# A change to a kernel

A Trainium2 kernel in raw Bass. Each change is traced through the code before it is run; then its result is given, and at the end why.

## The inputs

From the reference program:

~~~python
kernel_name = 'mk_hybrid_d1_jaxref_r4_7b71c8'
~~~

The reference program's inputs, by name, type and shape:

~~~text
L0_attn_a_x: float32 [8, 512, 256]
L0_attn_a_qkv_w: float32 [768, 256]
L0_attn_a_qkv_b: float32 [768]
L0_attn_a_out_w: float32 [256, 256]
L0_attn_a_out_b: float32 [256]
L0_attn_b_Wq: float32 [256, 256]
L0_attn_b_Wk: float32 [256, 256]
L0_attn_b_Wv: float32 [256, 256]
L0_attn_b_Wo: float32 [256, 256]
L0_ffn_Wq: float32 [256, 256]
L0_ffn_routers: float32 [255, 256]
L0_ffn_leaf_keys: float32 [256, 256]
L0_ffn_leaf_values: float32 [256, 256]
L0_ffn_Wout_w: float32 [256, 256]
L0_ffn_Wout_b: float32 [256]
~~~

## The kernel

This version passes the check below. Parts that the changes do not touch are left out, as marked.

~~~python
from contextlib import ExitStack
import numpy as np
import concourse.bass as bass
from concourse import mybir
F32 = mybir.dt.float32
BF16 = mybir.dt.bfloat16
ALU = mybir.AluOpType
ACT = mybir.ActivationFunctionType
AX_X = mybir.AxisListType.X
P = 128
BATCH, T, D = 8, 512, 256
HEADS = 16
DH = D // HEADS
PAIRS = DH // 2
TILES = T // P
KC = D // P
LEVELS = 8
LEAVES = 2 ** LEVELS
NODES = LEAVES - 1
EPS = 1e-5
THETA = 10000.0
SCALE = float(DH) ** -0.5
MASKED = -1e30
DMA = 16
GROUP = 4
GROUPS = HEADS // GROUP
COLS = 32
VALUE = DH + 1
QUERY_PARTS = (0, 0, 0, 1, 1, 2)
KEY_PARTS = (0, 1, 2, 0, 1, 0)
SPLITS = len(QUERY_PARTS)
SPLIT_ROWS = SPLITS * DH
SHIFT_ROW = SPLIT_ROWS
STACK_ROWS = SPLIT_ROWS + 1
STEPS = GROUPS * TILES
SLOTS = STEPS * GROUP
GROUP_SLOTS = SLOTS // GROUPS
LEAD = 24
SHIFT_LAG = 2
MIX_LAG = 8
OUT_LAG = MIX_LAG + 1
TURN_LAG = MIX_LAG + 4
RING = 4
SCORE_BANKS = 3
PHASES = 2 * BATCH
AHEAD = 3
FINISH_EARLY = (
# ... lines 48 to 54 left out
FINISH_LATE = (
# ... lines 56 to 62 left out
PREPARE_PLAIN = (
# ... lines 64 to 70 left out
PREPARE_CAUSAL = (
# ... lines 72 to 80 left out
PREPARE_FIRST = (
# ... lines 82 to 87 left out
FINISH_LAST = (
# ... lines 89 to 95 left out
LEAF_LEVELS = ((0, 1, 2, 3), (4, 5), (6,), (7,), (7,))
BANK_STEPS = ("turn_attended", "project_out", "turn_normed", "gates", "turn_leaves", "mix", "heads_k", "heads_q",
              "values")
PLAIN_DMAS, CAUSAL_DMAS = 2 * SPLITS, 4 * SPLITS
EVENTS = (
# ... lines 101 to 107 left out
def causal(n):
    return n >= PHASES - AHEAD or (n >= AHEAD and n % 2 == AHEAD % 2)
def element(n):
    if n >= PHASES - AHEAD:
        return n - PHASES + BATCH
    return n if n < AHEAD else (n - AHEAD) // 2 + (0 if causal(n) else AHEAD)
def alone(n):
    return n < 0 or n >= PHASES
def tiles(i, n):
    return range(2 * i, 2 * i + 2) if alone(n) else range(TILES)
def schedule(n):
    due = {}
    if n > 0:
        for slot, step, i in FINISH_EARLY if causal(n) and not (n + 1 < PHASES and causal(n + 1)) else FINISH_LATE:
            due.setdefault(slot, []).append((step, i, n - 1))
    for m in (n, n + 1):
        if 0 < m < PHASES:
            for slot, step, i in PREPARE_CAUSAL if causal(m) else PREPARE_PLAIN:
                if slot // SLOTS == n + 1 - m:
                    due.setdefault(slot % SLOTS, []).append((step, i, m))
    return due
def score_unit(n, slot):
    n, unit = n + (slot + LEAD) // SLOTS, (slot + LEAD) % SLOTS
    return n, unit, unit // 16, unit % 16 // TILES, unit % TILES
def score_bank(n, unit):
    return (unit + n % 2) % SCORE_BANKS
def units_since(n, unit):
    before = [(p, u) for p in (n - 1, n) for u in range(SLOTS) if (p, u) < (n, unit)]
    return next(i for i, (p, u) in enumerate(reversed(before)) if score_bank(p, u) == score_bank(n, unit))
def shift_due(n, unit):
    return unit % 16 == SHIFT_LAG and 16 < n * SLOTS + unit < PHASES * SLOTS + 16
def out_due(n, slot):
    if slot % GROUP_SLOTS == (GROUP_SLOTS - GROUP + TURN_LAG) % GROUP_SLOTS and (n > 0 or slot >= TURN_LAG):
        return (slot // GROUP_SLOTS - (1 if TURN_LAG >= GROUP else 0)) % GROUPS
    return None
def work_banks():
    uses = [(step, i, 0, -1) for step, i in PREPARE_FIRST if step in BANK_STEPS]
    for n in range(PHASES + 1):
        for slot in range(-LEAD if n == 0 else 0, SLOTS if n < PHASES else 0):
            if shift_due(*score_unit(n, slot)[:2]):
                uses.append(("turn_max", n, slot))
            if slot >= 0:
                if out_due(n, slot) is not None:
                    uses.append(("turn_out", n, slot))
                uses += [(step, i, m, n) for step, i, m in schedule(n).get(slot, ()) if step in BANK_STEPS]
    uses.append(("turn_out", PHASES, 0))
    uses += [(step, i, PHASES - 1, PHASES) for step, i in FINISH_LAST if step in BANK_STEPS]
    return {use: at % 2 for at, use in enumerate(uses)}
class Count:
    def __init__(self):
        self.n = dict.fromkeys(EVENTS, 0)
        self.last_read = {}
    def add(self, event, times=1):
        self.n[event] += times
    def some(self, event, back=0):
        return self.n[event] > back
    def of(self, event, back=0):
        return self.n[event] - back
    def next(self, event):
        self.add(event)
        return self.of(event)
def build(nc, x, w, out):
    with ExitStack() as ctx:
        def sb(name, shape, dt=F32):
            return ctx.enter_context(nc.sbuf_tensor(name, shape, dt))
        def bank(name, shape):
            return ctx.enter_context(nc.psum_tensor(name, shape, F32))
        def sem(name):
            return ctx.enter_context(nc.semaphore(name))
        weights = {k: sb(k, [P, KC, D]) for k in ("a_q", "a_k", "a_v", "a_o", "b_q", "b_k", "b_v", "b_o")}
        gate_w = sb("gate_w", [P, KC, D])
        leaf_w = sb("leaf_w", [P, KC, D])
        head_bias = {k: sb(k, [P, 2]) for k in ("a_q_bias", "a_k_bias")}
        wide_bias = {k: sb(k, [P, D]) for k in ("a_v_bias", "a_o_bias")}
        cosine = sb("cosine", [P, T])
        sine = sb("sine", [P, T])
        ident = sb("ident", [P, P])
        ident_b = sb("ident_b", [P, P], BF16)
        mask_b = sb("mask_b", [P, P], BF16)
        minus_half = sb("minus_half", [P, TILES])
        x_in = sb("x_in", [P, TILES, D])
        x_again = sb("x_again", [P, TILES, D])
        x_plain = sb("x_plain", [P, TILES, D])
        x_moved = sb("x_moved", [P, TILES, D])
        x_kept = sb("x_kept", [P, TILES, D])
        x_causal = sb("x_causal", [P, TILES, D])
        q_stack = [sb(f"q_stack{s}", [P, HEADS, T], BF16) for s in range(2)]
        k_stack = [sb(f"k_stack{s}", [P, HEADS, T], BF16) for s in range(2)]
        v_flat = [sb(f"v_ones{s}", [P, TILES * HEADS * VALUE + COLS - VALUE]) for s in range(2)]
        def values_of(s):
            return v_flat[s][:, 0:TILES * HEADS * VALUE].rearrange("p (t h d) -> p t h d", t=TILES, h=HEADS)
        turned_heads = sb("turned_heads", [P, KC, T])
        turned_block = sb("turned_block", [P, KC, T])
        attended = sb("attended", [P, TILES, D])
        parts = {k: [sb(f"{k}_part{i}", [P, 2, T], BF16) for i in range(3)] for k in "qk"}
        scratch = sb("scratch", [P, 5, 1024])
        probs = [sb(f"probs{i}", [P, GROUP, T]) for i in range(RING)]
        out_raw = [sb(f"out_raw{i}", [P, T]) for i in range(2)]
        neg_max = [sb(f"neg_max{i}", [P, TILES, GROUP], BF16) for i in range(2)]
        shift_rows = [sb(f"shift_rows{i}", [GROUP, T], BF16) for i in range(2)]
        inverse = sb("inverse", [P, TILES, GROUP])
        moments = sb("moments", [P, TILES, 6])
        spread = sb("spread", [P, TILES, 2])
        variance = sb("variance", [P, TILES])
        rstd = sb("rstd", [P, TILES])
        def tiles_of(i):
            return scratch[:, i, :].rearrange("p (t n) -> p t n", t=TILES)
        def halves_of(i):
            return scratch[:, i, :].rearrange("p (c n) -> p c n", c=2)
        def staged(i, n):
            room = (x_kept, x_causal)[i // 2][:, 2 * (i % 2):2 * (i % 2) + 2, :].rearrange("p t n -> p (t n)")
            return room[:, 0:KC * n].rearrange("p (k n) -> p k n", k=KC)
        normed_block, tanh_gates, leaf_probs = tiles_of(0), tiles_of(0), [tiles_of(1), tiles_of(2)]
        raw = dict(k=halves_of(0), q=halves_of(3))
        by_cos, by_sin = halves_of(1), halves_of(2)
        normed_heads = tiles_of(4)
        def rest_of(which, m):
            return halves_of(1) if which == "q" and not causal(m) else halves_of(4)
        ps_max = [bank(f"ps_max{i}", [P, T]) for i in range(SCORE_BANKS)]
        ps_key = [bank(f"ps_key{i}", [P, T]) for i in range(2)]
        ps_out = bank("ps_out", [P, T])
        ps_work = [bank(f"ps_work{i}", [P, T]) for i in range(2)]
        bank_of = {use: ps_work[i] for use, i in work_banks().items()}
        def by_tile(bank):
            return bank[:, :].rearrange("p (t n) -> p t n", t=2)
        def by_head(bank):
            return bank[:, :].rearrange("p (q j c) -> p q j c", q=TILES, j=GROUP)
        def as_rows(bank):
            return bank[0:GROUP, 0:T // 2].bitcast(BF16)
        on = {name: sem(name) for name in EVENTS}
        first_loaded = sem("first_loaded")
        fold_loaded = sem("fold_loaded")
        rest_loaded = sem("rest_loaded")
# ... lines 241 to 248 left out
        FIRST = ("a_k", "a_q", "a_v", "a_k_bias", "a_q_bias", "a_v_bias")
        FOLD = ("ffn_q", "routers", "leaf_values", "ffn_o", "ffn_bias")
        REST = ("a_o", "b_q", "b_k", "b_v", "b_o", "a_o_bias", "cosine", "sine")
        block = ctx.enter_context(nc.Block())
        def load_weight(eng, name, loaded):
            by_rows = lambda ap: ap.rearrange("(k p) n -> p k n", p=P)
            if name in weights:
                dst, src = weights[name][:, :, :], by_rows(w[name])
            elif name in head_bias:
                dst, src = head_bias[name][:, :], w[name]
            elif name in wide_bias:
                dst, src = wide_bias[name][:, :], w[name].partition_broadcast(P)
            elif name == "ffn_bias":
                dst, src = attended[:, 0, :], w[name].partition_broadcast(P)
            elif name in ("cosine", "sine"):
                dst, src = (cosine if name == "cosine" else sine)[:, :], w[name]
            else:
                at = FOLD.index(name)
                dst, src = staged(at, w[name].shape[1]), by_rows(w[name])
            eng.dma_start(dst, src).then_inc(loaded, DMA)
        def program(core, steps, opening, closing):
            def phase(n):
                due = schedule(n)
                for slot in range(SLOTS):
                    core(n, slot)
                    for step, i, m in due.get(slot, ()):
                        if step in steps:
                            steps[step](m, i, n, bank_of.get((step, i, m, n)))
# ... lines 277 to 286 left out
        def stream(m, n):
            if n >= m:
                return x_causal if causal(m) else x_plain
            return x_in if not causal(m) else x_moved if m < PHASES - 1 else x_plain
        def kept(m):
            return x_kept if m < PHASES - 2 else x_moved if m < PHASES - 1 else x_plain
        @block.sync
        def _(sp):
            count = Count()
            def one(tensor, e):
                return tensor[e].rearrange("(t p) d -> p t d", p=P)
            def load_x(m):
                if count.some("normed"):
                    sp.wait_ge(on["normed"], count.of("normed"))
                    sp.nop(nofuse=True)
                sp.dma_start(x_in[:, :, :], one(x, element(m))).then_inc(on["x_loaded"], DMA)
            def load_again(m):
                if count.some("x_ready"):
                    sp.wait_ge(on["x_ready"], count.of("x_ready"))
                    sp.nop(nofuse=True)
                sp.dma_start(x_again[:, :, :], one(x, element(m))).then_inc(on["x_again"], DMA)
            def core(n, slot):
                if slot == 0:
                    if n > 0:
                        count.add("keyed_full", SLOTS)
                    if n + 1 < PHASES and not causal(n + 1):
                        load_x(n + 1)
                if slot == 40 and not causal(n):
                    load_again(n)
            def stack(m, which, part):
                dst = (q_stack if which == "q" else k_stack)[m % 2]
                held = on["stacked0"] if m % 2 == 0 else on["stacked1"]
                for r, holds in enumerate(QUERY_PARTS if which == "q" else KEY_PARTS):
                    if holds == part and causal(m):
                        for c in range(2):
                            rows = slice(r + SPLITS * PAIRS * c, r + SPLITS * PAIRS * (c + 1), SPLITS)
                            sp.dma_start(dst[rows, :, :], parts[which][part][:, c, :]).then_inc(held, DMA)
                    elif holds == part:
                        sp.dma_start(dst[r:SPLIT_ROWS:SPLITS, :, :], parts[which][part][:, :, :]).then_inc(held, DMA)
            def stack_high(which):
                def step(m, i, n, bank):
                    count.add("high")
                    if i == 0:
                        return
                    if count.some("keyed_full"):
                        sp.wait_ge(on["keyed_full"], count.of("keyed_full"))
                        sp.nop(nofuse=True)
                    sp.wait_ge(on["high"], count.of("high"))
                    sp.nop(nofuse=True)
                    stack(m, which, 0)
                return step
            def stack_middle(which):
                def step(m, i, n, bank):
                    count.add("middle")
                    if i == 1:
                        sp.wait_ge(on["middle"], count.of("middle"))
                        sp.nop(nofuse=True)
                        stack(m, which, 1)
                return step
            def stack_low(which):
                def step(m, i, n, bank):
                    count.add("low")
                    if i == 1:
                        sp.wait_ge(on["low"], count.of("low"))
                        sp.nop(nofuse=True)
                        stack(m, which, 2)
                return step
            def normalize(m, i, n, bank):
                count.add("normed")
            def move():
                sp.wait_ge(on["x_ready"], count.of("x_ready"))
                sp.nop(nofuse=True)
                sp.wait_ge(on["normed"], count.of("normed"))
                sp.nop(nofuse=True)
                if count.some("kept"):
                    sp.wait_ge(on["kept"], count.of("kept") * DMA)
                    sp.nop(nofuse=True)
                sp.dma_start(x_moved[:, :, :], x_plain[:, :, :]).then_inc(on["moved"], DMA)
                count.add("moved")
            def keep():
                sp.wait_ge(on["x_ready"], count.of("x_ready"))
                sp.nop(nofuse=True)
                sp.wait_ge(on["moved"], count.of("moved") * DMA)
                sp.nop(nofuse=True)
                sp.dma_start(x_kept[:, :, :], x_moved[:, :, :]).then_inc(on["kept"], DMA)
                count.add("kept")
            def project_out(m, i, n, bank):
                count.add("x_ready")
                if i == 1 and causal(m) and n < PHASES - AHEAD:
                    keep()
                    move()
            def mix(m, i, n, bank):
# ... lines 379 to 383 left out
                if causal(m) and (i == 1 or alone(n)):
                    sp.wait_ge(on["x_ready"], count.of("x_ready"))
                    sp.nop(nofuse=True)
                    some = tiles(i, n)
                    sp.dma_start(one(out, element(m))[:, some[0]:some[-1] + 1, :],
                                 x_causal[:, some[0]:some[-1] + 1, :]).then_inc(on["stored"], DMA)
                    count.add("stored")
            def opening():
                pass
            sp.sem_inc(on["stored"], DMA)
            count.add("stored")
            load_x(0)
            for name in FIRST:
                load_weight(sp, name, first_loaded)
            for name in FOLD:
                load_weight(sp, name, fold_loaded)
            for name in REST:
                load_weight(sp, name, rest_loaded)
            program(core, dict(high_k=stack_high("k"), middle_k=stack_middle("k"),
                                          low_k=stack_low("k"), high_q=stack_high("q"),
                                          middle_q=stack_middle("q"), low_q=stack_low("q"),
                                          normalize=normalize, project_out=project_out, mix=mix),
                    opening, opening)
            sp.wait_ge(on["stored"], count.of("stored") * DMA)
        @block.gpsimd
        def _(pool):
            count = Count()
            for t in (ident, mask_b):
                pool.memset(t[:, :], 0.0).then_inc(zeroed, 1)
            pool.memset(minus_half[:, :], -0.5).then_inc(zeroed, 1)
            for s in range(2):
                pool.memset(v_flat[s][:, TILES * HEADS * VALUE:], 0.0).then_inc(zeroed, 1)
                pool.memset(values_of(s)[:, :, :, DH:VALUE], 1.0).then_inc(constants, 1)
            pool.wait_ge(zeroed, 5)
            pool.affine_select(out=ident[:, :], in_=ident[:, :], compare_op=ALU.not_equal, fill=1.0, base=0,
                               pattern=[[-1, P]], channel_multiplier=1).then_inc(constants, 1)
            pool.affine_select(out=mask_b[:, :], in_=mask_b[:, :], compare_op=ALU.is_ge, fill=MASKED, base=0,
                               pattern=[[-1, P]], channel_multiplier=1).then_inc(constants, 1)
            ones = parts["k"][2][0:HEADS, 0, :]
            pool.memset(ones, 1.0).then_inc(ones_made, 1)
            pool.wait_ge(ones_made, 1)
            for s in range(2):
                pool.dma_start(k_stack[s][SHIFT_ROW:STACK_ROWS, :, :], ones).then_inc(ones_set, DMA)
            def send_shift(n, slot):
                n, unit, g, _, _ = score_unit(n, slot)
                if not shift_due(n, unit):
                    return
                n, g = (n, g - 1) if g else (n - 1, GROUPS - 1)
                pool.wait_ge(on["shift_row"], count.next("shift_row"))
                pool.nop(nofuse=True)
                sent = on["shift_sent0"] if g % 2 == 0 else on["shift_sent1"]
                pool.dma_start(q_stack[n % 2][SHIFT_ROW:STACK_ROWS, GROUP * g:GROUP * (g + 1), :],
                               shift_rows[g % 2][:, :]).then_inc(sent, DMA)
            def core(n, slot):
                send_shift(n, slot)
                step, r = slot // 4, slot % 4
                if r == 3:
                    count.add("exp_done", GROUP)
                    if causal(n):
                        kb = step % TILES
                        tile = probs[step % RING][:, :, P * kb:P * kb + P]
                        pool.wait_ge(on["exp_done"], count.of("exp_done"))
                        pool.nop(nofuse=True)
                        pool.affine_select(out=tile, in_=tile, compare_op=ALU.is_ge, fill=0.0, base=0,
                                           pattern=[[0, GROUP], [1, P]], channel_multiplier=-1)\
                            .then_inc(on["causal_done"], 1)
            def add_bias(dst, i, bias):
                two = dst[:, 2 * i:2 * i + 2, :]
                row = wide_bias[bias][:, :].unsqueeze(1).broadcast_to([P, 2, D])
                pool.tensor_tensor(two, two, row, ALU.add).then_inc(on["biased"], 1)
            def bias_input(m, i, n, bank):
                if not causal(m):
                    if i == 0:
                        pool.wait_ge(on["x_again"], count.next("x_again") * DMA)
                        pool.nop(nofuse=True)
                    add_bias(x_again, i, "a_o_bias")
            def spread_step(m, i, n, bank):
                pool.wait_ge(on["variance"], count.next("variance"))
                pool.nop(nofuse=True)
                some = slice(tiles(i, n)[0], tiles(i, n)[-1] + 1)
                pool.tensor_tensor(rstd[:, some], variance[:, some], minus_half[:, some], ALU.pow)\
                    .then_inc(on["rstd"], 1)
            def normalize(m, i, n, bank):
                count.add("normed")
            def products(which):
                def step(m, i, n, bank):
                    if not causal(m):
                        return
                    c = i // 2
                    if i % 2 == 0:
                        pool.wait_ge(on["raw_ready"], count.next("raw_ready"))
                        pool.nop(nofuse=True)
                    if i == 0 and count.some("rotated"):
                        pool.wait_ge(on["rotated"], count.of("rotated"))
                        pool.nop(nofuse=True)
                    dst, factor = (by_sin, sine) if i % 2 else (by_cos, cosine)
                    pool.tensor_tensor(dst[:, c, :], raw[which][:, c, :], factor[:, :], ALU.mult)\
                        .then_inc(on["product_done"], 1)
                return step
            def heads(m, i, n, bank):
                if not causal(m):
                    count.add("raw_ready")
            def rotate(m, i, n, bank):
                if causal(m):
                    count.add("rotated")
            def low_part(which):
                def step(m, i, n, bank):
                    if m == 0 and which == "k" and i == 0:
                        pool.wait_ge(ones_set, 2 * DMA)
                    pool.wait_ge(on["middle"], count.next("middle"))
                    pool.nop(nofuse=True)
                    pool.tensor_tensor(parts[which][2][:, i, :], rest_of(which, m)[:, i, :], parts[which][1][:, i, :],
                                       ALU.subtract).then_inc(on["low"], 1)
                return step
            def opening():
                pool.wait_ge(rest_loaded, DMA * len(REST))
                for slot in range(-LEAD, 0):
                    send_shift(0, slot)
            def closing():
                pass
# ... lines 504 to 509 left out
        def _(act):
            count = Count()
            act.wait_ge(constants, 4)
            act.activation(ident_b[:, :], ident[:, :], ACT.Copy).then_inc(rounded, 1)
            act.wait_ge(first_loaded, DMA * len(FIRST))
            def core(n, slot):
                step, j = slot // GROUP, slot % GROUP
                kb = step % TILES
                q0 = P * kb if causal(n) else 0
                if j == 0:
                    if count.some("mixed_done", RING - 1):
                        act.wait_ge(on["mixed_done"], count.of("mixed_done", RING - 1))
                    count.add("mixed_done")
                act.wait_ge(on["keyed_full"], count.next("keyed_full"))
                act.activation(probs[step % RING][:, j, q0:T], ps_key[slot % 2][:, 0:T - q0], ACT.Exp,
                               scale=SCALE).then_inc(on["exp_done"], 1)
                ended = (GROUP_SLOTS - GROUP + OUT_LAG) % GROUP_SLOTS
                if slot % GROUP_SLOTS == ended and (n > 0 or slot >= GROUP_SLOTS):
                    copy_out((slot // GROUP_SLOTS - 1) % GROUPS, OUT_LAG // GROUP)
            def copy_out(g, begun):
                act.wait_ge(on["mixed_done"], count.of("mixed_done", begun))
                act.activation(out_raw[g % 2][:, :], ps_out[:, :], ACT.Copy).then_inc(on["out_ready"], 1)
            def opening():
                pass
            def closing():
                copy_out(GROUPS - 1, 0)
            def turn(m, i, n, bank):
                act.wait_ge(on["turned_full"], count.next("turned_full"))
                dst = turned_heads if n < m else turned_block
                act.activation(dst[:, :, 2 * P * i:2 * P * i + 2 * P],
                               bank[:, :].rearrange("p (k n) -> p k n", k=KC), ACT.Copy).then_inc(on["turned"], 1)
            def gates(m, i, n, bank):
                act.wait_ge(on["gates_full"], count.next("gates_full"))
                act.activation(tanh_gates[:, 2 * i:2 * i + 2, 0:NODES], by_tile(bank)[:, :, 0:NODES], ACT.Tanh,
                               scale=0.5).then_inc(on["gates"], 1)
            def heads(which):
                def step(m, i, n, bank):
                    act.wait_ge(on["heads_full"], count.next("heads_full"))
                    dst = raw[which][:, i, :]
                    if causal(m):
                        act.activation(dst, bank[:, :], ACT.Copy).then_inc(on["raw_ready"], 1)
                    else:
                        act.activation(dst, bank[:, :], ACT.Identity,
                                       bias=head_bias[f"a_{which}_bias"][:, i:i + 1]).then_inc(on["raw_ready"], 1)
                    count.add("raw_ready")
                return step
            def high_part(which):
                def step(m, i, n, bank):
                    if causal(m):
                        act.wait_ge(on["rotated"], count.next("rotated"))
                    else:
                        act.wait_ge(on["raw_ready"], count.of("raw_ready"))
                    act.activation(parts[which][0][:, i, :], raw[which][:, i, :], ACT.Copy).then_inc(on["high"], 1)
                return step
            def middle_part(which):
                def step(m, i, n, bank):
                    act.wait_ge(on["rest"], count.next("rest"))
                    act.activation(parts[which][1][:, i, :], rest_of(which, m)[:, i, :], ACT.Copy)\
                       .then_inc(on["middle"], 1)
                return step
            def values(m, i, n, bank):
                count.add("values_full")
                if causal(m):
                    act.wait_ge(on["values_full"], count.of("values_full"))
                    act.activation(values_of(m % 2)[:, 2 * i:2 * i + 2, :, 0:DH],
                                   by_tile(bank).rearrange("p t (h d) -> p t h d", h=HEADS), ACT.Copy)\
                       .then_inc(on["values_ready"], 1)
            program(core, dict(turn_attended=turn, turn_normed=turn, turn_leaves=turn, gates=gates,
                                           heads_k=heads("k"), heads_q=heads("q"), high_k=high_part("k"),
                                           high_q=high_part("q"), middle_k=middle_part("k"),
                                           middle_q=middle_part("q"), values=values), opening, closing)
        @block.vector
        def _(dve):
            count = Count()
            def largest(n, slot):
                at = n, slot
                n, unit, g, j, qt = score_unit(n, slot)
                if n < PHASES:
                    keys = P * (qt + 1) if causal(n) else T
                    dve.wait_ge(on["scores_full"], count.next("scores_full"))
                    dve.tensor_reduce(out=neg_max[g % 2][:, qt, j:j + 1], in_=ps_max[score_bank(n, unit)][:, 0:keys],
                                      axis=AX_X, op=ALU.max, negate=True).then_inc(on["max_done"], 1)
                if shift_due(n, unit):
                    h, bank = (g + 1) % 2, bank_of["turn_max", *at]
                    sent = on["shift_sent0"] if h == 0 else on["shift_sent1"]
                    dve.wait_ge(on["shift_full"], count.next("shift_full"))
                    if count.some(f"shift_sent{h}"):
                        dve.wait_ge(sent, count.of(f"shift_sent{h}") * DMA)
                    count.add(f"shift_sent{h}")
                    dve.tensor_copy(shift_rows[h][:, :], as_rows(bank)).then_inc(on["shift_row"], 1)
            def divide(g, bank):
                turned = by_head(bank)
                if count.some("attended"):
                    dve.wait_ge(on["attended"], count.of("attended"))
                count.add("attended")
                dve.wait_ge(on["out_turned"], count.next("out_turned"))
                dve.reciprocal(inverse[:, :, :], turned[:, :, :, DH]).then_inc(on["inverse_done"], 1)
                dve.wait_ge(on["inverse_done"], count.next("inverse_done"))
                dst = attended[:, :, GROUP * DH * g:GROUP * DH * (g + 1)].rearrange("p q (j d) -> p q j d", j=GROUP)
                dve.tensor_tensor(dst, turned[:, :, :, 0:DH],
                                  inverse[:, :, :].unsqueeze(3).broadcast_to([P, TILES, GROUP, DH]), ALU.mult)\
                   .then_inc(on["attended"], 1)
            def core(n, slot):
                largest(n, slot)
                if out_due(n, slot) is not None:
                    divide(out_due(n, slot), bank_of["turn_out", n, slot])
            def opening():
                dve.wait_ge(fold_loaded, DMA * len(FOLD))
                dve.wait_ge(fold_full, 1)
                for c in range(KC):
                    dve.tensor_copy(gate_w[:, c, 0:NODES], ps_max[c][:, 0:NODES]).then_inc(folded, 1)
                    dve.tensor_tensor(leaf_w[:, c, :], ps_key[c][:, 0:D], attended[:, 0, :], ALU.add)\
                       .then_inc(leaf_sum, 1)
                dve.wait_ge(leaf_sum, KC)
                dve.tensor_scalar(leaf_w[:, :, :], leaf_w[:, :, :], 2.0 ** -LEVELS, None, ALU.mult).then_inc(folded, 1)
                for slot in range(-LEAD, 0):
                    largest(0, slot)
            def closing():
                divide(GROUPS - 1, bank_of["turn_out", PHASES, 0])
            def add(m, i, bank, src):
                two = slice(2 * i, 2 * i + 2)
                dst = x_causal if causal(m) else x_plain
                dve.wait_ge(on["added_full"], count.next("added_full"))
                dve.tensor_tensor(dst[:, two, :], by_tile(bank), src[:, two, :], ALU.add).then_inc(on["x_ready"], 1)
                count.add("x_ready")
            def project_out(m, i, n, bank):
                if i == 0 and causal(m):
                    dve.wait_ge(on["kept"], count.of("kept") * DMA)
                    dve.wait_ge(on["stored"], count.next("stored") * DMA)
                elif not causal(m):
                    dve.wait_ge(on["biased"], count.next("biased"))
                    if i == 0 and count.some("moved"):
                        dve.wait_ge(on["moved"], count.of("moved") * DMA)
                add(m, i, bank, kept(m) if causal(m) else x_again)
                if i == 1 and causal(m) and n < PHASES - AHEAD:
                    count.add("kept")
                    count.add("moved")
            def mix(m, i, n, bank):
                add(m, i, bank, stream(m, n))
                if i == 1 and m < 2:
                    count.add("moved")
                    count.add("kept", m)
            def moments_step(m, i, n, bank):
                src = stream(m, n)
                if src is x_in and i == 0:
                    dve.wait_ge(on["x_loaded"], count.next("x_loaded") * DMA)
                elif src is x_moved and i == 0:
                    dve.wait_ge(on["moved"], count.of("moved") * DMA)
                elif n >= m or m == PHASES - 1:
                    dve.wait_ge(on["x_ready"], count.of("x_ready"))
                for t in (2 * i, 2 * i + 1):
                    last = dve.bn_stats(moments[:, t, :], src[:, t, :])
                last.then_inc(on["moments_done"], 1)
                count.add("moments_done")
            def spread_step(m, i, n, bank):
                dve.wait_ge(on["moments_done"], count.of("moments_done"))
                dve.nop(nofuse=True)
                some = tiles(i, n)
                for t in some:
                    last = dve.bn_aggr(spread[:, t, :], moments[:, t, :])
                last.then_inc(on["spread_done"], 1)
                dve.wait_ge(on["spread_done"], count.next("spread_done"))
                some = slice(some[0], some[-1] + 1)
                dve.tensor_scalar(variance[:, some], spread[:, some, 1], EPS, None, ALU.add)\
                   .then_inc(on["variance"], 1)
            def normalize(m, i, n, bank):
                src = stream(m, n)
                if i == 0 or alone(n):
                    dve.wait_ge(on["rstd"], count.next("rstd"))
# ... lines 679 to 684 left out
                for t in (2 * i, 2 * i + 1):
                    last = dve.tensor_scalar(dst[:, t, :], src[:, t, :], spread[:, t, 0:1], rstd[:, t:t + 1],
                                             ALU.subtract, ALU.mult)
                last.then_inc(on["normed"], 1)
            def leaves(m, i, n, bank):
                some, i = tiles(i // len(LEAF_LEVELS), n), i % len(LEAF_LEVELS)
# ... lines 691 to 695 left out
                for level in LEAF_LEVELS[i]:
# ... lines 697 to 701 left out
                    if level == 0:
                        dve.tensor_scalar(below[:, :, :, 0], gate, -1.0, 1.0, ALU.mult, ALU.add)
                        last = dve.tensor_scalar(below[:, :, :, 1], gate, 1.0, None, ALU.add)
                    else:
                        dve.wait_ge(on["level_done"], count.of("level_done"))
                        if left:
                            last = dve.scalar_tensor_tensor(out=below[:, :, :, 0], in0=gate, scalar=1.0, in1=above,
                                                            op0=ALU.subtract, op1=ALU.mult, reverse0=True)
                        if right:
                            last = dve.scalar_tensor_tensor(out=below[:, :, :, 1], in0=gate, scalar=1.0, in1=above,
                                                            op0=ALU.add, op1=ALU.mult)
                    last.then_inc(on["level_done"], 1)
                    count.add("level_done")
            def rotate(which):
                def step(m, i, n, bank):
                    if not causal(m):
                        return
                    if i == 0:
                        count.add("product_done", 4)
                        dve.wait_ge(on["product_done"], count.of("product_done"))
                        dve.tensor_tensor(raw[which][:, 0, :], by_cos[:, 0, :], by_sin[:, 1, :], ALU.subtract)\
                           .then_inc(on["rotated"], 1)
                    else:
                        dve.tensor_tensor(raw[which][:, 1, :], by_sin[:, 0, :], by_cos[:, 1, :], ALU.add)\
                           .then_inc(on["rotated"], 1)
                return step
            def rest_part(which):
                def step(m, i, n, bank):
                    dve.wait_ge(on["high"], count.next("high"))
                    if which == "q" and causal(m):
                        dve.wait_ge(on["low"], count.of("low"))
                    dve.tensor_tensor(rest_of(which, m)[:, i, :], raw[which][:, i, :], parts[which][0][:, i, :],
                                      ALU.subtract).then_inc(on["rest"], 1)
                    count.add("rest")
                return step
            def low_step(m, i, n, bank):
                count.add("low")
            def values(m, i, n, bank):
                dst = values_of(m % 2)[:, 2 * i:2 * i + 2, :, 0:DH]
                src = by_tile(bank).rearrange("p t (h d) -> p t h d", h=HEADS)
                if m == 0 and i == 0:
                    dve.wait_ge(first_loaded, DMA * len(FIRST))
                count.add("values_full")
                if not causal(m):
                    dve.wait_ge(on["values_full"], count.of("values_full"))
                    bias = wide_bias["a_v_bias"][:, :].rearrange("p (h d) -> p h d", h=HEADS).unsqueeze(1)
                    dve.tensor_tensor(dst, src, bias.broadcast_to([P, 2, HEADS, DH]), ALU.add)\
                       .then_inc(on["values_ready"], 1)
            program(core, dict(project_out=project_out, mix=mix, moments=moments_step, spread=spread_step,
                                           normalize=normalize, leaves=leaves, rotate_k=rotate("k"),
                                           rotate_q=rotate("q"), rest_k=rest_part("k"), rest_q=rest_part("q"),
                                           low_k=low_step, low_q=low_step, values=values),
                    opening, closing)
        @block.tensor
        def _(pe):
            count = Count()
            def take(bank, event):
                if bank.name in count.last_read:
                    read, n = count.last_read[bank.name]
                    pe.wait_ge(on[read], count.of(read, count.n[read] - n))
                count.add(event)
                count.last_read[bank.name] = event, count.n[event]
            pe.wait_ge(constants, 4)
            pe.wait_ge(rounded, 1)
            pe.wait_ge(first_loaded, DMA * len(FIRST))
            def scores(n, unit, g, j, qt):
                if unit == 0:
                    held = on["stacked0"] if n % 2 == 0 else on["stacked1"]
                    count.add(f"stacked{n % 2}", CAUSAL_DMAS if causal(n) else PLAIN_DMAS)
                    pe.wait_ge(held, count.of(f"stacked{n % 2}") * DMA)
                h = GROUP * g + j
                keys = P * (qt + 1) if causal(n) else T
                back = units_since(n, unit)
                if count.some("max_done", back):
                    pe.wait_ge(on["max_done"], count.of("max_done", back))
                count.add("max_done")
                dst = ps_max[score_bank(n, unit)]
                last = pe.matmul(dst[:, 0:keys], q_stack[n % 2][0:SPLIT_ROWS, h, P * qt:P * qt + P],
                                 k_stack[n % 2][0:SPLIT_ROWS, h, 0:keys], start=True, stop=not causal(n))
                if causal(n):
                    last = pe.matmul(dst[:, keys - P:keys], ident_b[:, :], mask_b[:, :], start=False, stop=True)
                last.then_inc(on["scores_full"], 1)
            def turn_max(g, begun, bank):
                pe.wait_ge(on["max_done"], count.of("max_done", begun))
                take(bank, "shift_row")
                for qt in range(TILES):
                    last = pe.transpose(as_rows(bank)[:, P * qt:P * qt + P], neg_max[g % 2][:, qt, :], ident_b[:, :])
                last.then_inc(on["shift_full"], 1)
            def ahead(n, slot):
                at = n, slot
                n, unit, g, j, qt = score_unit(n, slot)
                if n < PHASES:
                    scores(n, unit, g, j, qt)
                if shift_due(n, unit):
                    turn_max((g - 1) % GROUPS, SHIFT_LAG + 1 if n < PHASES else 0, bank_of["turn_max", *at])
            def by_key(n, slot):
                step, j = slot // GROUP, slot % GROUP
                g, kb = step // TILES, step % TILES
                q0 = P * kb if causal(n) else 0
                if kb == 0 and j == 0:
                    sent = on["shift_sent0"] if g % 2 == 0 else on["shift_sent1"]
                    pe.wait_ge(sent, count.next(f"shift_sent{g % 2}") * DMA)
                if count.some("exp_done", 1):
                    pe.wait_ge(on["exp_done"], count.of("exp_done", 1))
                count.add("exp_done")
                h = GROUP * g + j
                pe.matmul(ps_key[slot % 2][:, 0:T - q0], k_stack[n % 2][0:STACK_ROWS, h, P * kb:P * kb + P],
                          q_stack[n % 2][0:STACK_ROWS, h, q0:T], start=True, stop=True).then_inc(on["keyed_full"], 1)
            def mixed(n, step, begun):
                g, kb = step // TILES, step % TILES
                q0 = P * kb if causal(n) else 0
                if causal(n):
                    pe.wait_ge(on["causal_done"], count.next("causal_done"))
                else:
                    pe.wait_ge(on["exp_done"], count.of("exp_done", begun))
# ... lines 817 to 822 left out
                for j in range(GROUP):
                    at = VALUE * (HEADS * kb + GROUP * g + j)
                    last = pe.matmul(ps_out[COLS * j:COLS * j + COLS, q0:T], v_flat[n % 2][:, at:at + COLS],
                                     probs[step % RING][:, j, q0:T], start=(kb == 0), stop=(kb == TILES - 1),
                                     tile_position=(0, COLS * j))
                last.then_inc(on["mixed_done"], 1)
            def turn_out(g, bank):
                pe.wait_ge(on["out_ready"], count.of("out_ready"))
                take(bank, "attended")
                for qt in range(TILES):
                    last = pe.transpose(bank[:, P * qt:P * qt + P], out_raw[g % 2][:, P * qt:P * qt + P], ident[:, :])
                last.then_inc(on["out_turned"], 1)
            def core(n, slot):
                ahead(n, slot)
                if out_due(n, slot) is not None:
                    turn_out(out_due(n, slot), bank_of["turn_out", n, slot])
                by_key(n, slot)
                if slot % GROUP == MIX_LAG % GROUP:
                    step = (slot - MIX_LAG) // GROUP
                    if step >= 0:
                        mixed(n, step, MIX_LAG - GROUP + 1)
                    elif n > 0:
                        mixed(n - 1, step + STEPS, MIX_LAG - GROUP + 1)
            def opening():
                pe.wait_ge(fold_loaded, DMA * len(FOLD))
                for c in range(KC):
                    for k in range(KC):
                        pe.matmul(ps_max[c][:, 0:NODES], staged(0, D)[:, k, P * c:P * c + P], staged(1, NODES)[:, k, :],
                                  start=(k == 0), stop=(k == KC - 1))
                for c in range(KC):
                    for k in range(KC):
                        last = pe.matmul(ps_key[c][:, 0:D], staged(2, D)[:, k, P * c:P * c + P], staged(3, D)[:, k, :],
                                         start=(k == 0), stop=(k == KC - 1))
                last.then_inc(fold_full, 1)
                pe.wait_ge(folded, KC + 1)
                pe.wait_ge(ones_set, 2 * DMA)
                for slot in range(-LEAD, 0):
                    ahead(0, slot)
            def closing():
                for late in range(MIX_LAG // GROUP):
                    step = STEPS - MIX_LAG // GROUP + late
                    mixed(PHASES - 1, step, SLOTS - GROUP * (step + 1))
                turn_out(GROUPS - 1, bank_of["turn_out", PHASES, 0])
            def turn_tiles(src, i, bank):
                take(bank, "turned")
                for k in range(KC):
                    for t in range(2):
                        last = pe.transpose(by_tile(bank)[:, k, P * t:P * t + P], src[:, 2 * i + t, P * k:P * k + P],
                                            ident[:, :])
                last.then_inc(on["turned_full"], 1)
            def turn_attended(m, i, n, bank):
                pe.wait_ge(on["attended"], count.of("attended"))
                turn_tiles(attended, i, bank)
            def turn_normed(m, i, n, bank):
                pe.wait_ge(on["normed"], count.next("normed"))
                turn_tiles(normed_heads if n < m else normed_block, i, bank)
            def turn_leaves(m, i, n, bank):
                if i == 0 or alone(n):
                    count.add("level_done", LEVELS + 1)
                    pe.wait_ge(on["level_done"], count.of("level_done"))
                turn_tiles(leaf_probs[(LEVELS - 1) % 2], i, bank)
            def rows(turned, weight, i, bank, width, read):
                pe.wait_ge(on["turned"], count.of("turned"))
                take(bank, read)
                for t in range(2):
                    tile = slice(P * (2 * i + t), P * (2 * i + t + 1))
                    for k in range(KC):
                        last = pe.matmul(by_tile(bank)[:, t, 0:width], turned[:, k, tile], weight[:, k, 0:width],
                                         start=(k == 0), stop=(k == KC - 1))
                return last
            def project_out(m, i, n, bank):
                rows(turned_block, weights["b_o" if causal(m) else "a_o"], i, bank, D, "x_ready")\
                    .then_inc(on["added_full"], 1)
            def gates(m, i, n, bank):
                rows(turned_block, gate_w, i, bank, NODES, "gates").then_inc(on["gates_full"], 1)
            def mix(m, i, n, bank):
                rows(turned_block, leaf_w, i, bank, D, "x_ready")\
                    .then_inc(on["added_full"], 1)
            def values(m, i, n, bank):
                rows(turned_heads, weights["b_v" if causal(m) else "a_v"], i, bank, D, "values_ready")\
                    .then_inc(on["values_full"], 1)
            def heads(which):
                def step(m, i, n, bank):
                    weight = weights[("b_" if causal(m) else "a_") + which]
                    pe.wait_ge(on["turned"], count.of("turned"))
                    take(bank, "raw_ready")
                    for k in range(KC):
                        last = pe.matmul(bank[:, :], weight[:, k, P * i:P * i + P], turned_heads[:, k, :],
                                         start=(k == 0), stop=(k == KC - 1))
                    last.then_inc(on["heads_full"], 1)
                return step
            program(core, dict(turn_attended=turn_attended, turn_normed=turn_normed,
# ... lines 915 to 917 left out
def by_pairs(weight):
    inner = weight.shape[1:]
    return np.moveaxis(weight.reshape((HEADS, PAIRS, 2) + inner), (0, 1, 2), (2, 1, 0)).reshape((D,) + inner)
def by_dims(weight):
    inner = weight.shape[1:]
    return np.moveaxis(weight.reshape((HEADS // 2, 2, DH) + inner), (0, 1, 2), (2, 0, 1)).reshape((D,) + inner)
def rope_tables():
    rates = np.float32(THETA) ** (-(np.float32(2.0) * np.arange(PAIRS, dtype=np.float32)) / np.float32(DH))
    angles = np.repeat(rates.astype(np.float32), HEADS)[:, None] * np.arange(T, dtype=np.float32)[None, :]
    return np.cos(angles).astype(np.float32), np.sin(angles).astype(np.float32)
def kernel(**inputs):
# ... lines 929 to 944 left out
    w = {n[3:]: nc.dram_tensor(n, v.shape, F32, kind="ExternalInput").ap() for n, v in arrays.items()}
    out = nc.dram_tensor("out", (BATCH, T, D), F32, kind="ExternalOutput").ap()
# ... lines 947 to 949 left out
~~~

## The check

Each version is built for the chip and then run in the instruction-level simulator with its race detector on. The run must end, and the outputs must be finite and agree with the reference within bounds. A version can fail by a data race, a semaphore race, a deadlock, NaN or inf, wrong values, a read of memory that it has not written, or a refusal by the build. The simulator fills memory that was never written with NaN and refuses most reads of bytes that still belong to an earlier tile. The race detector takes semaphore waits and drains, with what follows from them, as order. Queue order serves between TensorE's matmuls and transposes, except in the row-tile case below; on another engine it does not order a compute instruction's write after an earlier compute instruction's read, whatever the distance. It also counts as data races, when nothing orders them, two engines on one PSUM bank and 32-partition quadrant, reads included; two matmuls from different row tiles of one tiling mode into one bank and quadrant; and two Pool instructions in which different Q7 cores both read or both write the same 16 partitions, the cores being counted from each operand's start partition. A wait on an engine's compute instruction covers its earlier compute instructions. Most reads of SBUF or PSUM bytes last written under another tensor's name are refused, padding included.

## Change 1, to the kernel above

~~~diff
--- before.py
+++ after.py
@@ -183,7 +183,7 @@
         sine = sb("sine", [P, T])
         ident = sb("ident", [P, P])
         ident_b = sb("ident_b", [P, P], BF16)
-        mask_b = sb("mask_b", [P, P], BF16)
+        mask_b = sb("mask_b", [P, T], BF16)
         minus_half = sb("minus_half", [P, TILES])
         x_in = sb("x_in", [P, TILES, D])
         x_again = sb("x_again", [P, TILES, D])
@@ -204,7 +204,8 @@
         probs = [sb(f"probs{i}", [P, GROUP, T]) for i in range(RING)]
         out_raw = [sb(f"out_raw{i}", [P, T]) for i in range(2)]
         neg_max = [sb(f"neg_max{i}", [P, TILES, GROUP], BF16) for i in range(2)]
-        shift_rows = [sb(f"shift_rows{i}", [GROUP, T], BF16) for i in range(2)]
+        shift_both = sb("shift_rows", [COLS + GROUP, T], BF16)
+        shift_rows = [shift_both[COLS * i:COLS * i + GROUP, :] for i in range(2)]
         inverse = sb("inverse", [P, TILES, GROUP])
         moments = sb("moments", [P, TILES, 6])
         spread = sb("spread", [P, TILES, 2])
@@ -417,7 +418,7 @@
             pool.wait_ge(zeroed, 5)
             pool.affine_select(out=ident[:, :], in_=ident[:, :], compare_op=ALU.not_equal, fill=1.0, base=0,
                                pattern=[[-1, P]], channel_multiplier=1).then_inc(constants, 1)
-            pool.affine_select(out=mask_b[:, :], in_=mask_b[:, :], compare_op=ALU.is_ge, fill=MASKED, base=0,
+            pool.affine_select(out=mask_b[:, T - P:], in_=mask_b[:, T - P:], compare_op=ALU.is_ge, fill=MASKED, base=0,
                                pattern=[[-1, P]], channel_multiplier=1).then_inc(constants, 1)
             ones = parts["k"][2][0:HEADS, 0, :]
             pool.memset(ones, 1.0).then_inc(ones_made, 1)
@@ -433,7 +434,7 @@
                 pool.nop(nofuse=True)
                 sent = on["shift_sent0"] if g % 2 == 0 else on["shift_sent1"]
                 pool.dma_start(q_stack[n % 2][SHIFT_ROW:STACK_ROWS, GROUP * g:GROUP * (g + 1), :],
-                               shift_rows[g % 2][:, :]).then_inc(sent, DMA)
+                               shift_rows[g % 2]).then_inc(sent, DMA)
             def core(n, slot):
                 send_shift(n, slot)
                 step, r = slot // 4, slot % 4
@@ -587,8 +588,14 @@
                 if n < PHASES:
                     keys = P * (qt + 1) if causal(n) else T
                     dve.wait_ge(on["scores_full"], count.next("scores_full"))
-                    dve.tensor_reduce(out=neg_max[g % 2][:, qt, j:j + 1], in_=ps_max[score_bank(n, unit)][:, 0:keys],
-                                      axis=AX_X, op=ALU.max, negate=True).then_inc(on["max_done"], 1)
+                    src, dst = ps_max[score_bank(n, unit)][:, 0:keys], neg_max[g % 2][:, qt, j:j + 1]
+                    if causal(n):
+                        dve.tensor_tensor_reduce(out=src, in0=src, in1=mask_b[:, T - keys:], scale=-1.0,
+                                                 scalar=-MASKED, op0=ALU.add, op1=ALU.min, accum_out=dst)\
+                           .then_inc(on["max_done"], 1)
+                    else:
+                        dve.tensor_reduce(out=dst, in_=src, axis=AX_X, op=ALU.max, negate=True)\
+                           .then_inc(on["max_done"], 1)
                 if shift_due(n, unit):
                     h, bank = (g + 1) % 2, bank_of["turn_max", *at]
                     sent = on["shift_sent0"] if h == 0 else on["shift_sent1"]
@@ -596,7 +603,7 @@
                     if count.some(f"shift_sent{h}"):
                         dve.wait_ge(sent, count.of(f"shift_sent{h}") * DMA)
                     count.add(f"shift_sent{h}")
-                    dve.tensor_copy(shift_rows[h][:, :], as_rows(bank)).then_inc(on["shift_row"], 1)
+                    dve.tensor_copy(shift_rows[h], as_rows(bank)).then_inc(on["shift_row"], 1)
             def divide(g, bank):
                 turned = by_head(bank)
                 if count.some("attended"):
@@ -776,11 +783,8 @@
                     pe.wait_ge(on["max_done"], count.of("max_done", back))
                 count.add("max_done")
                 dst = ps_max[score_bank(n, unit)]
-                last = pe.matmul(dst[:, 0:keys], q_stack[n % 2][0:SPLIT_ROWS, h, P * qt:P * qt + P],
-                                 k_stack[n % 2][0:SPLIT_ROWS, h, 0:keys], start=True, stop=not causal(n))
-                if causal(n):
-                    last = pe.matmul(dst[:, keys - P:keys], ident_b[:, :], mask_b[:, :], start=False, stop=True)
-                last.then_inc(on["scores_full"], 1)
+                pe.matmul(dst[:, 0:keys], q_stack[n % 2][0:SPLIT_ROWS, h, P * qt:P * qt + P],
+                          k_stack[n % 2][0:SPLIT_ROWS, h, 0:keys], start=True, stop=True).then_inc(on["scores_full"], 1)
             def turn_max(g, begun, bank):
                 pe.wait_ge(on["max_done"], count.of("max_done", begun))
                 take(bank, "shift_row")
~~~

### Trace

**Step 1. Hunks, in order.**
- `mask_b` grows from [P, P] to [P, T] BF16.
- The two `shift_rows` tensors of [4, T] become one tensor, `shift_both`, of [36, T]. `shift_rows[i]` becomes an access pattern on partitions 32i to 32i+3.
- The Pool `affine_select` now covers only `mask_b[:, T - P:]`, columns 384 to 511.
- The Pool DMA source becomes `shift_rows[g % 2]` with no slice.
- In `largest`, causal phases use `tensor_tensor_reduce`. It reads `ps_max` and `mask_b`, writes back to `ps_max`, and gives `accum_out` to `neg_max`. Other phases keep `tensor_reduce`.
- The DVE copy writes `shift_rows[h]`.
- In `scores`, the mask matmul is removed. One matmul with `start=True, stop=True` increments `scores_full`.

**Step 2. Is all of mask_b written before it is read?** `for t in (ident, mask_b): pool.memset(t[:, :], 0.0)` takes the full tile, so all 512 columns become 0. The zeroing increments are 2 + 1 + 2 = 5, and `pool.wait_ge(zeroed, 5)` stands before the select. The select then rewrites 384 to 511 with pattern `[[-1, P]]` and `channel_multiplier=1`. The index restarts at the slice, so column 384+k holds 0 where p >= k and -1e30 elsewhere. Columns 0 to 383 remain 0. No byte is left unwritten.

**Step 3. Does the DVE have an order after that Pool write?** Previously only PE read `mask_b`. The vector block has no printed wait on `constants`. Its opening has `dve.wait_ge(fold_full, 1)`. PE increments `fold_full` on the last fold matmul, and PE issues that after `pe.wait_ge(constants, 4)`. The `constants` increments are two memsets of ones and two selects, 4 in all, so 4 requires both selects. Pool select, PE wait, matmul completion and DVE wait form a chain. The first causal phase is n = 3 (AHEAD), well after it.

**Step 4. Mask alignment.** For qt = 0, keys = 128 and `mask_b[:, T - keys:]` is 384 to 511, the triangle alone. For qt = 1, keys = 256 and columns 256 to 511 give 128 zeros and then the triangle. For qt = 3, keys = 512, giving 384 zeros and then the triangle. Shapes match `src`, [128, keys]. The removed matmul added identity times the triangle into `keys - P:keys`, which are the same positions.

**Step 5. Arithmetic.** Each element is s + mask, scaled by -1, and reduced by min starting from `-MASKED` = 1e30. An allowed element gives -s and a masked one about 1e30. The min is -max of the allowed scores, equal to the former `negate=True` result. This rests on scale acting before the reduction and `scalar` being the start value, as the argument names suggest. The Trainium skill does not say. The diagonal always allows k = p, so no row is fully masked, and no infinity arises.

**Step 6. Operand legality.** The skill page "PSUM — Partial Sum Buffer" allows a VectorE instruction at most one tensor input from PSUM, and wants 4-byte writes there. Here in0 is PSUM and in1 is SBUF, and `out=src` is F32. The accumulator goes to `neg_max`, BF16 in SBUF, at an even byte address. With min as op1, nothing is summed in low precision; the result is one rounding of a maximum, as before. Whether the builder takes a BF16 `accum_out` here is not settled by any printed line. The two-SBUF-inputs hang cannot arise, because only one tensor input is in SBUF.

**Step 7. The new DVE write into ps_max.** Could the next matmul into that bank race with it? Unit 0 of n = 3 uses bank (0+1)%3 = 1, and unit 3 also uses bank 1. For unit 3, `units_since` is 2, so PE waits for `max_done` at the count before its own minus 2, which is unit 0's reduction. That increment sits on the instruction doing the PSUM write. Across n = 3 to n = 4, unit 63 of n = 3 is bank 64%3 = 1, and unit 0 of n = 4 is bank 0, last used by unit 62; back = 1 and the wait covers unit 62. Unit 1 then takes bank 1, last used by unit 63, again with back = 1. The reverse side is `dve.wait_ge(on["scores_full"], ...)`.

Is a DVE write ordered against the DVE's own earlier read of that bank? The chain is earlier DVE, `max_done`, PE matmul, `scores_full`, DVE. The in-place read and write lie in one instruction over identical addresses, with no shift.

**Step 8. Stale values or written-bits.** The negated scores stay in the bank after the reduction. Nobody else reads `ps_max` in the printed steady code; `by_key` recomputes its scores into `ps_key`. Each next matmul has `start=True`, which overwrites its columns. A causal unit with keys = 128 is read only over `0:keys`, so old columns beyond are not used. Removing the second matmul also removes `start=False`, and no accumulation remains open.

**Step 9. Semaphore counts.** `scores_full` still gets one increment per unit, now from the only matmul. `max_done` gets one on either branch. No wait was deleted. `turn_max` still waits `max_done` less SHIFT_LAG + 1 = 3 units, unit 15 being the last of the group at unit 18. `neg_max` reuse two groups later is ordered through a later `scores_full`, issued on PE after the transposes and complete in their order.

**Step 10. shift_rows in one tensor.** h = 0 takes partitions 0 to 3, h = 1 takes 32 to 35, and 36 rows cover both, so they share no partition. The DVE copy reads PSUM partitions 0 to 3 and writes from partition 32, a quadrant start. It has one input, so no quadrant rule on inputs applies. Column count is T = 512 on both sides: `as_rows` is 256 F32 words seen as 512 BF16. The DMA moves [4, 512] to [1, 4, 512], the same shapes as before. The `shift_row` wait orders DMA after copy, and `shift_sent0`/`shift_sent1` order the next copy after the DMA. Partitions 4 to 31 are never read.

**Step 11. Space.** `mask_b` gains 768 bytes per partition, and the merge of two 1024-byte tensors into one returns 1024. The net is 256 bytes less.

**Step 12. Forecast.** No race, count mismatch or unwritten byte turned up. The riskiest new access is the DVE read and in-place write of `ps_max` with `mask_b`. Its bank is closed by `pe.wait_ge(on["max_done"], count.of("max_done", back))` and its mask by `fold_full` behind `constants`. What remains is the reduction's exact semantics and the builder's acceptance of a BF16 accumulator. The version is expected to pass.

Verdict before the run: it passes the check (chance of passing: 77 in 100).

### Result

The version passed the check. It also gave the right result on a Trainium2 chip.

## Why change 1 passed

A near version failed with a data race:

~~~text
RaceCondition: Single-core race (core 0)
WRITE(masked) without proper synchronization with prior op WRITE(masked) which is DVE instruction #354, but this WRITE is only synchronized with DVE instructions through #352.
Prior Instruction I-5695 : DVE TENSOR_TENSOR_REDUCE_ADD_MIN wait:S[scores_full]>=194 out=[dt.bfloat16@masked_set:[[512, 128], [1, 256]], dt.bfloat16@neg_max0_set+4:[[16, 128], [1, 1]]] in=[dt.float32@ps_max2_set:[[512, 128], [1, 256]], dt.bfloat16@mask_b_set+256:[[512, 128], [1, 256]], 1000000000000000000000000000000, -1] isa_opcode=174 verify=True op_name=TENSOR_TENSOR_REDUCE_ADD_MIN rd1_en=True subdim=0 shape=CustomDveShape.TTSS imm2=0.0 row=1 perf_max=0 stateful=False 
[cut]
~~~

From that version to this one:

~~~diff
--- before.py
+++ after.py
@@ -185,5 +185,4 @@
         ident_b = sb("ident_b", [P, P], BF16)
         mask_b = sb("mask_b", [P, T], BF16)
-        masked = sb("masked", [P, T], BF16)
         minus_half = sb("minus_half", [P, TILES])
         x_in = sb("x_in", [P, TILES, D])
@@ -592,5 +591,5 @@
                     src, dst = ps_max[score_bank(n, unit)][:, 0:keys], neg_max[g % 2][:, qt, j:j + 1]
                     if causal(n):
-                        dve.tensor_tensor_reduce(out=masked[:, 0:keys], in0=src, in1=mask_b[:, T - keys:], scale=-1.0,
+                        dve.tensor_tensor_reduce(out=src, in0=src, in1=mask_b[:, T - keys:], scale=-1.0,
                                                  scalar=-MASKED, op0=ALU.add, op1=ALU.min, accum_out=dst)\
                            .then_inc(on["max_done"], 1)
~~~

The risky place is the full-size output that `tensor_tensor_reduce` must write beside its accumulator. `out=src` puts it in the score bank it just read, and three banks rotate. Before PE refills a bank it executes `pe.wait_ge(on["max_done"], count.of("max_done", back))`, and DVE then waits on `scores_full`. So each DVE write is ordered after the previous DVE write to that same bank.

The near version sent this output to one shared `masked`. Its message names the prior write: `scores_full` >= 194, `ps_max2_set`, 256 columns, which is phase 3, unit 1. The second instruction is cut off; it is likely unit 2. Unit 2 uses bank 0, last used by unit 63 of phase 2, so `back` is 2 and PE waited for `max_done` 194 - 2 = 192. Unit 1's reduction is the 194th, so nothing orders it before unit 2's write to `masked`. The "#352" is not reduction 192: `divide` runs at slot 40, between units 0 and 1, and its wait on `inverse_done` orders the DVE through its reciprocal, unit 0's reduction included. With the reciprocal, the multiply and unit 1's reduction in a row, that fits "#354" against "only synchronized with DVE instructions through #352", if no scheduled step falls between them; the step tables are not printed.

The rule comes from the message and the check's text: writes by two DVE instructions to the same bytes need a semaphore chain or an explicit drain, and queue order does not serve. The bank chain comes from the code.

The trace in hindsight. The forecast was right. Step 7 decided it: it asked whether the DVE write is ordered against earlier DVE work on that bank and followed `max_done`, the PE matmul and `scores_full`. Recounted, its banks and `back` values of 2, 1 and 1 hold, as do the 5 zeroings, the 4 constants, unit 18's reach back to unit 15, and 768 - 1024 = -256 bytes. Step 5 guessed at the order of scale and start value, and step 6 left open the BF16 `accum_out`; the build and the correct results in the simulator and on the chip settle both for these inputs. The near version on a chip: not run.

To carry over. When a fused reduction on VectorE gains a by-product output, check that each write to that buffer is ordered after the previous one by a wait or an explicit drain. A chain that protects rotating PSUM banks reaches back only to the last use of the same bank, so it does not cover a single shared scratch tensor.
